# A change to a kernel

A Trainium2 kernel in raw Bass. Each change is traced through the code before it is run; then its result is given, and at the end why.

## The inputs

From the reference program:

~~~python
kernel_name = 'mk_adaln_ffn_d1_seqx_r4_bf0c65'
~~~

The reference program's inputs, by name, type and shape:

~~~text
x: float32 [32, 64, 1024]
cond_128: float32 [32, 128]
fside_S_0: float32 [64]
L0_cond_weight: float32 [64, 16, 9]
L0_cond_c_weight: float32 [64, 128]
L0_ffn_A_w: float32 [512, 1024]
L0_ffn_B_w: float32 [1024, 512]
L0_ffn_Wq_w: float32 [16, 1024]
L0_ffn_keys: float32 [64, 16]
~~~

## The kernel

This version passes the check below.

~~~python
from contextlib import ExitStack
import concourse.bass as bass
from concourse import mybir
ALU = mybir.AluOpType
ACT = mybir.ActivationFunctionType
F32 = mybir.dt.float32
F32R = mybir.dt.float32r
P = 128
TAKEN = -float(2**127)
SCALING = 2.0
NT = 16
TW = 5
NN = 4
NG = 2
CI = 16
R = 8
LB = 128
NM = LB + 1
LK = LB // 2
L = 1024
J = 512
RD = 16
JQ = J + RD
HB = JQ // 2
E = 64
RANK = 8
JC = J // P
D = 128
SMALL_CW, SMALL_C, SMALL_B, SMALL_K = 0, 64, 96, 100
SMALL = 164
def adaln_ffn(nc, x_blocks, x_rows, conv_w, a_wq, b_w, small, out):
    with ExitStack() as ctx:
        def sb(name, shape, dt=F32):
            return ctx.enter_context(nc.sbuf_tensor(name, shape, dt))
        def ps(name, shape):
            return ctx.enter_context(nc.psum_tensor(name, shape, F32))
        def sem(name):
            return ctx.enter_context(nc.semaphore(name))
        XB, XN = 3, 4
        XE, XO = NG * NN * (LK + 1), NG * NN * LK
        XS, XG = XE + XO, NN * NM
        ident = sb("ident", [P, P])
        ones = sb("ones", [P, P])
        x_blk = sb("x_blk", [P, XB, XS + 2 * XO])
        x_hi = sb("x_hi", [P, 2, 3 * XO], F32R)
        x_lo = sb("x_lo", [P, 2, 3 * XO], F32R)
        x_nat = sb("x_nat", [P, XN, L])
        b_raw = x_nat
        w_raw = sb("w_raw", [P, 2, 2, NG, P])
        w_hi = sb("w_hi", [P, 2, NG, P], F32R)
        w_lo = sb("w_lo", [P, 2, NG, P], F32R)
        ws_raw = sb("ws_raw", [P, 2, NG, P])
        ws_hi = sb("ws_hi", [P, NG, P], F32R)
        ws_lo = sb("ws_lo", [P, NG, P], F32R)
        conv_s = sb("conv_s", [P, NG, NN, LK])
        h_c = sb("h_c", [P, 2, NG, NN, LB])
        h_t = sb("h_t", [P, R, P])
        h_hi = sb("h_hi", [P, 2, R, P], F32R)
        h_lo = sb("h_lo", [P, 2, R, P], F32R)
        a_raw = sb("a_raw", [P, R, JQ])
        a_hi = sb("a_hi", [P, R, JQ], F32R)
        a_lo = sb("a_lo", [P, R, JQ], F32R)
        b_hi = sb("b_hi", [P, JC, L], F32R)
        b_lo = sb("b_lo", [P, JC, L], F32R)
        sm = sb("sm", [P, SMALL])
        cw = sb("cw", [P, 2 * NG, R, CI])
        u = sb("u", [P, 2 * NG, 32])
        z_g = sb("z_g", [P, J])
        zt_hi = sb("zt_hi", [P, 2, JC, P], F32R)
        zt_lo = sb("zt_lo", [P, 2, JC, P], F32R)
        q_s = sb("q_s", [P, P])
        q_t = sb("q_t", [P, P])
        sc = sb("sc", [P, E])
        sc_a = sb("sc_a", [P, E])
        sc_b = sb("sc_b", [P, E])
        top_a = sb("top_a", [P, 8])
        top_b = sb("top_b", [P, 8])
        neg_max = sb("neg_max", [P, 1])
        e_all = sb("e_all", [P, E])
        e_top = sb("e_top", [P, E])
        e_sum = sb("e_sum", [P, 1])
        e_inv = sb("e_inv", [P, 1])
        z_t = a_raw[:, 2, 0:J]
        zt_raw = [a_raw[:, b, 0:J].rearrange("p (tb c tl) -> p tb c tl", tb=4, c=JC) for b in range(2)]
        z_dram = nc.dram_tensor("z_dram", (4, 32, 4, P), F32, kind="Internal").ap()
        p_conv = ps("p_conv", [P, NG + 1, 512])
        p_z = ps("p_z", [P, 2, 512])
        p_out = ps("p_out", [P, 2, 512])
        p_t = ps("p_t", [P, 512])
        s_ones = sem("s_ones")
        s_iz = sem("s_iz")
        s_ident = sem("s_ident")
        s_w = [sem(f"s_w{k}") for k in range(2)]
        s_x0 = [sem(f"s_x0{g}") for g in range(NG)]
        s_x1 = [sem(f"s_x1{g}") for g in range(NG)]
        s_xb = [sem(f"s_xb{k}") for k in range(XB)]
        s_xn = [sem(f"s_xn{k}") for k in range(XN)]
        s_a = [sem(f"s_a{r}") for r in range(R)]
        s_b = [sem(f"s_b{c}") for c in range(JC)]
        s_small = sem("s_small")
        s_st = [sem(f"s_st{k}") for k in range(XN)]
        s_whi = sem("s_whi")
        s_wlo = sem("s_wlo")
        s_xhi = sem("s_xhi")
        s_xlo = sem("s_xlo")
        s_xd = sem("s_xd")
        s_ws = sem("s_ws")
        s_wshi = sem("s_wshi")
        s_wslo = sem("s_wslo")
        s_cs = sem("s_cs")
        s_cu = sem("s_cu")
        s_hw = sem("s_hw")
        s_conv = sem("s_conv")
        s_hc = sem("s_hc")
        s_tr = sem("s_tr")
        s_hhi = sem("s_hhi")
        s_hlo = sem("s_hlo")
        s_ahi = sem("s_ahi")
        s_alo = sem("s_alo")
        s_bhi = sem("s_bhi")
        s_blo = sem("s_blo")
        s_cw = sem("s_cw")
        s_up = sem("s_up")
        s_u = sem("s_u")
        s_zq = sem("s_zq")
        s_z = sem("s_z")
        s_q = sem("s_q")
        s_qz = sem("s_qz")
        s_ahd = sem("s_ahd")
        s_qtp = sem("s_qtp")
        s_qt = sem("s_qt")
        s_scp = sem("s_scp")
        s_nm = sem("s_nm")
        s_e = sem("s_e")
        s_dve = sem("s_dve")
        s_alone = sem("s_alone")
        s_zg = sem("s_zg")
        s_zt = sem("s_zt")
        s_zo = sem("s_zo")
        s_zi = sem("s_zi")
        s_zthi = sem("s_zthi")
        s_ztlo = sem("s_ztlo")
        s_out = sem("s_out")
        s_added = sem("s_added")
        block = ctx.enter_context(nc.Block())
        STEPS = 7
        A_DVE = (5, 7)
        A_ACT = tuple(r for r in range(R) if r not in A_DVE)
        def a_hi_done(r):
            return (s_ahd, A_DVE.index(r) + 1) if r in A_DVE else (s_ahi, A_ACT.index(r) + 1)
        def x_split_count(t):
            return NG * (t + 1) if t < 2 else t + 3
        def x_lo_done(t, g=NG - 1):
            return s_xlo, x_split_count(t) + (g + 1 - NG if t < 2 else 0)
        def x_part(x, t, k):
            if t < 2:
                return x[:, k * XG:(k + 1) * XG]
            return x[:, 0:XS] if t < TW else x[:, 0:3 * XO]
        def x_raw(t, k):
            return x_part(x_blk[:, t % XB] if t < TW else x_blk[:, t % XB, XE:], t, k)
        def rows_done(t, g):
            return (s_hc, NG * t + g + 1) if t < TW else (s_hw, NG * (t - TW) + g + 1)
        def conv_rows(t, g):
            if t == 0 and g == 0:
                return p_conv[:, 0:2, 0:256]
            bank = p_conv[:, NG if t == 0 else g, :] if t != 1 else p_out[:, g, :]
            return bank.rearrange("q (ab nk) -> q ab nk", ab=2)
        def z_bank(t, k):
            return (p_out if t == 1 else p_z)[:, k, :]
        def scores_at(t):
            return z_bank(t, 0)[:, HB:HB + E]
        def parts(t):
            if t == NT - 1:
                return ((p_out[:, 0, :], 0, 512), (p_out[:, 1, 0:256], 512, 768), (p_z[:, 0, 0:256], 768, 1024))
            return ((p_out[:, 0, :], 0, 512), (p_out[:, 1, :], 512, 1024))
        @block.sync
        def _(sp):
            def load_blocks(t):
                if t >= XB:
                    sp.wait_ge(s_xhi, x_split_count(t - XB))
                    sp.wait_ge(*x_lo_done(t - XB))
                sp.dma_start(x_blk[:, t % XB, 0:XS], x_blocks[t]).then_inc(s_xb[t % XB], 16)
            def load_rows(t):
                if t >= XN:
                    sp.wait_ge(s_st[t % XN], 32 * (t // XN))
                else:
                    sp.wait_ge(s_blo, t + 1)
                sp.dma_start(x_nat[:, t % XN, :], x_rows[t]).then_inc(s_xn[t % XN], 16)
            def store(t):
                for k, (_, lo, hi) in enumerate(parts(t)):
                    sp.wait_ge(s_added, 2 * t + k + 1)
                    sp.dma_start(out[t][:, lo:hi], x_nat[:, t % XN, lo:hi]).then_inc(s_st[t % XN], 16)
            sp.dma_start(w_raw[:, 0], conv_w[:, 0]).then_inc(s_w[0], 16)
            for g in range(NG):
                sp.dma_start(x_part(x_blk[:, 0], 0, g), x_part(x_blocks[0], 0, g)).then_inc(s_x0[g], 16)
            for g in range(NG):
                sp.dma_start(x_part(x_blk[:, 1], 1, g), x_part(x_blocks[1], 1, g)).then_inc(s_x1[g], 16)
            load_blocks(2)
            for r in range(R):
                sp.dma_start(a_raw[:, r, :], a_wq[:, r]).then_inc(s_a[r], 16)
            load_blocks(3)
            for c in range(JC):
                sp.dma_start(b_raw[:, c, :], b_w[:, c]).then_inc(s_b[c], 16)
            load_blocks(4)
            sp.dma_start(w_raw[:, 1], conv_w[:, 1]).then_inc(s_w[1], 16)
            def z_out(t):
                sp.wait_ge(s_zt, t + 1)
                if t >= 1:
                    sp.wait_ge(s_zi, 16 * t)
                for tb in range(4):
                    sp.dma_start(z_dram[:, :, tb, :].rearrange("q jl x -> jl q x"),
                                 z_t[32 * tb:32 * tb + 32].rearrange("p (q x) -> p q x", q=4)).then_inc(s_zo, 16)
            def z_in(t):
                sp.wait_ge(s_zo, 64 * (t + 1))
                if t >= 2:
                    sp.wait_ge(s_ztlo, t - 1)
                sp.dma_start(zt_raw[t % 2].rearrange("p tb c tl -> p (tb c tl)"),
                             z_dram.rearrange("q jl tb x -> (q jl) (tb x)")).then_inc(s_zi, 16)
            load_blocks(5)
            load_blocks(6)
            z_out(0)
            z_in(0)
            load_rows(0)
            z_out(1)
            load_rows(1)
            z_in(1)
            load_rows(2)
            load_rows(3)
            for i in range(2, NT):
                z_out(i)
                if 2 < i and i + 4 < NT:
                    load_blocks(i + 4)
                z_in(i)
                store(i - 2)
                if 1 <= i - 2 and i + 1 < NT:
                    load_rows(i + 1)
            store(NT - 2)
            store(NT - 1)
            for k in range(XN):
                last = NT - XN + k
                sp.wait_ge(s_st[k], 32 * (last // XN) + 16 * len(parts(last)))
        @block.gpsimd
        def _(pool):
            nc.gpsimd.memset(ones[:], 1.0).then_inc(s_ones, 1)
            nc.gpsimd.memset(ident[:], 0.0).then_inc(s_iz, 1)
            nc.gpsimd.memset(q_s[:], 0.0).then_inc(s_qz, 1)
            pool.wait_ge(s_iz, 1)
            nc.gpsimd.affine_select(out=ident[:], in_=ident[:], compare_op=ALU.not_equal, fill=1.0, base=0,
                                    pattern=[[-1, P]], channel_multiplier=1).then_inc(s_ident, 1)
            pool.wait_ge(s_small, 16)
            nc.gpsimd.tensor_copy(cw[:], sm[:, SMALL_CW:SMALL_CW + 64].rearrange("d (g c) -> d g c", c=CI).unsqueeze(2)
                                  .to_broadcast([P, 2 * NG, R, CI])).then_inc(s_cw, 1)
        @block.scalar
        def _(act):
            def high(dst, src, s):
                nc.scalar.activation(dst, src, ACT.Copy).then_inc(s, 1)
            def split_w(pair):
                act.wait_ge(s_w[pair], 16)
                if pair == 1:
                    act.wait_ge(s_conv, NG * 8)
                high(w_hi[:], w_raw[:, pair], s_whi)
            def split_x(t, k=0):
                if t >= 2:
                    act.wait_ge(s_conv, NG * (t - 1))
                    act.wait_ge(s_xb[t % XB], 16 * (t // XB + (t % XB == 2)))
                else:
                    act.wait_ge((s_x0, s_x1)[t][k], 16)
                if t >= TW:
                    act.wait_ge(s_xd, t - TW + 1)
                high(x_part(x_hi[:, t % 2], t, k), x_raw(t, k), s_xhi)
            def sum_w(pair):
                act.wait_ge(s_ws, pair + 1)
                if pair == 1:
                    act.wait_ge(s_conv, NG * 8)
                high(ws_hi[:], ws_raw[:, pair], s_wshi)
            def add_u(t, g):
                act.wait_ge(s_conv, NG * t + g + 1)
                if t == 0:
                    act.wait_ge(s_u, 1)
                if t >= 2:
                    act.wait_ge(s_tr, NG * (t - 2) + g + 1)
                for n in range(NN):
                    at = t % 8 * NN + n
                    last = nc.scalar.activation(h_c[:, t % 2, g, n, :].rearrange("q (ab k) -> q ab k", ab=2),
                                                conv_rows(t, g)[:, :, n * LK:(n + 1) * LK],
                                                ACT.Identity, bias=u[:, t // 8 * NG + g, at:at + 1])
                last.then_inc(s_hc, 1)
            def add_u_shared(t):
                act.wait_ge(s_cs, t - TW + 1)
                if t > TW:
                    act.wait_ge(s_hw, NG * (t - TW))
                for g in range(NG):
                    for n in range(NN):
                        at = t % 8 * NN + n
                        last = nc.scalar.activation(conv_s[:, g, n, :], p_conv[:, NG, (g * NN + n) * LK:(g * NN + n + 1) * LK],
                                                    ACT.Identity, bias=u[:, t // 8 * NG + g, at:at + 1])
                    last.then_inc(s_cu, 1)
            def split_h(t):
                act.wait_ge(s_tr, NG * (t + 1))
                if t >= 2:
                    act.wait_ge(s_z, t - 1)
                high(h_hi[:, t % 2], h_t[:], s_hhi)
            def split_a(r):
                act.wait_ge(s_a[r], 16)
                high(a_hi[:, r, :], a_raw[:, r, :], s_ahi)
            def split_b(c):
                act.wait_ge(s_b[c], 16)
                high(b_hi[:, c, :], b_raw[:, c, :], s_bhi)
            def split_z(t):
                act.wait_ge(s_zi, 16 * (t + 1))
                if t >= 2:
                    act.wait_ge(s_out, 2 * (t - 1))
                high(zt_hi[:, t % 2].rearrange("j c (tb tl) -> j c tb tl", tb=4), zt_raw[t % 2].rearrange("j tb c tl -> j c tb tl"),
                     s_zthi)
            def take_q(i):
                act.wait_ge(s_zq, i + 1)
                if i == 0:
                    act.wait_ge(s_qz, 1)
                if i >= 1:
                    act.wait_ge(s_qtp, i)
                nc.scalar.activation(q_s[:, 0:RD], z_bank(i, 1)[:, J - HB:HB], ACT.Copy).then_inc(s_q, 1)
            def copy_q(i):
                act.wait_ge(s_qtp, i + 1)
                nc.scalar.activation(q_t[:], p_t[:, 0:P], ACT.Copy).then_inc(s_qt, 1)
            def exp(i):
                act.wait_ge(s_nm, i + 1)
                nc.scalar.activation(e_all[:], sc[:], ACT.Exp, bias=neg_max[:]).then_inc(s_e, 1)
            act.dma_start(sm[:], small).then_inc(s_small, 16)
            split_w(0)
            split_x(0, 0)
            split_x(0, 1)
            split_x(1, 0)
            split_x(1, 1)
            add_u(0, 0)
            add_u(0, 1)
            split_x(2)
            split_h(0)
            for r in A_ACT:
                split_a(r)
            add_u(1, 0)
            add_u(1, 1)
            split_x(3)
            add_u(2, 0)
            add_u(2, 1)
            take_q(0)
            copy_q(0)
            split_h(1)
            add_u(3, 0)
            add_u(3, 1)
            exp(0)
            split_x(4)
            split_b(0)
            split_h(2)
            take_q(1)
            split_b(1)
            copy_q(1)
            split_b(2)
            split_b(3)
            take_q(2)
            exp(1)
            split_z(0)
            copy_q(2)
            split_h(3)
            exp(2)
            add_u(4, 0)
            add_u(4, 1)
            split_z(1)
            sum_w(0)
            split_x(5)
            split_h(4)
            for i in range(3, NT):
                take_q(i)
                copy_q(i)
                exp(i)
                if i + 2 < NT:
                    add_u_shared(i + 2)
                split_z(i - 1)
                if i == 5:
                    split_w(1)
                    sum_w(1)
                if i + 2 < NT:
                    split_h(i + 2)
                if i + 3 < NT:
                    split_x(i + 3)
            split_z(NT - 1)
        @block.tensor
        def _(pe):
            def direct(t, g, ab, k, first, last):
                w, x = ((w_hi, x_hi), (w_hi, x_lo), (w_lo, x_hi))[k]
                blocks = x[:, t % 2, g * XG:(g + 1) * XG]
                even = blocks[:, 0:NN * (LK + 1)].rearrange("p (n k) -> p n k", n=NN)
                odd = blocks[:, NN * (LK + 1):].rearrange("p (n k) -> p n k", n=NN)
                for s, half in enumerate((odd, even[:, :, 1:LK + 1]) if ab else (even[:, :, 0:LK], odd)):
                    mm = nc.tensor.matmul(conv_rows(t, g)[:, ab, :], w[:, s, g, :], half,
                                          start=first and s == 0, stop=last and s == 1)
                return mm
            def conv_direct(t, g):
                pe.wait_ge(s_xhi, x_split_count(t) + (g - 1 if t < 2 else 0))
                if t >= 3:
                    pe.wait_ge(*rows_done(t - 1, g))
                for ab in range(2):
                    direct(t, g, ab, 0, True, False)
                    direct(t, g, ab, 2, False, False)
                    pe.wait_ge(*x_lo_done(t, g))
                    mm = direct(t, g, ab, 1, False, True)
                mm.then_inc(s_conv, 1)
            def conv_first():
                pe.wait_ge(s_whi, 1)
                pe.wait_ge(s_xhi, 1)
                for ab in range(2):
                    direct(0, 0, ab, 0, True, False)
                pe.wait_ge(s_xlo, 1)
                for ab in range(2):
                    direct(0, 0, ab, 1, False, False)
                pe.wait_ge(s_wlo, 1)
                for ab in range(2):
                    mm = direct(0, 0, ab, 2, False, True)
                mm.then_inc(s_conv, 1)
                conv_direct(0, 1)
            def conv_third():
                pe.wait_ge(s_xhi, x_split_count(2))
                pe.wait_ge(*rows_done(0, 0))
                for ab in range(2):
                    for k, last in ((0, False), (2, False), (1, True)):
                        if k == 1:
                            pe.wait_ge(*x_lo_done(2))
                        for g in range(NG):
                            mm = direct(2, g, ab, k, k == 0, last)
                            if last and ab == 1:
                                mm.then_inc(s_conv, 1)
            def conv_products(t, g, dst, ws, part):
                for k, (w, x) in enumerate(((ws[0], x_hi), (ws[1], x_hi), (ws[0], x_lo))):
                    if x is x_lo:
                        pe.wait_ge(*x_lo_done(t))
                    at = (part * NG + g) * 256
                    mm = nc.tensor.matmul(dst, w, x[:, t % 2, at:at + 256], start=k == 0, stop=k == 2)
                return mm
            def conv_shared(t):
                pair = t // 8
                if t == TW or t == 8:
                    pe.wait_ge(s_wshi, pair + 1)
                    pe.wait_ge(s_wslo, pair + 1)
                    pe.wait_ge(s_whi, pair + 1)
                    pe.wait_ge(s_wlo, pair + 1)
                pe.wait_ge(s_xhi, x_split_count(t))
                if t > TW:
                    pe.wait_ge(s_cu, NG * (t - TW))
                for g in range(NG):
                    mm = conv_products(t, g, p_conv[:, NG, g * 256:(g + 1) * 256],
                                       (ws_hi[:, g, :], ws_lo[:, g, :]), 0)
                mm.then_inc(s_cs, 1)
                for g in range(NG):
                    pe.wait_ge(*rows_done(t - 1, g))
                    for ab in range(2):
                        mm = conv_products(t, g, p_conv[:, g, ab * 256:(ab + 1) * 256],
                                           (w_hi[:, ab, g, :], w_lo[:, ab, g, :]), 1 + ab)
                    mm.then_inc(s_conv, 1)
            def conv(t):
                if t >= TW:
                    conv_shared(t)
                else:
                    for g in range(NG):
                        conv_direct(t, g)
            def z_product(t, k, banks, chunks):
                if chunks[0] == 0:
                    if k == 0 and 1 in banks:
                        pe.wait_ge(s_hhi, t + 1)
                        if t == 1:
                            pe.wait_ge(s_hc, 2 * NG)
                        if t == 2:
                            pe.wait_ge(s_zg, 2)
                        if t >= 3:
                            pe.wait_ge(s_zg, 2 * t)
                    if k == 1 and 1 in banks:
                        pe.wait_ge(s_hlo, t + 1)
                h, a = ((h_hi, a_hi), (h_lo, a_hi), (h_hi, a_lo))[k]
                for r in chunks:
                    if t == 0 and k == 0:
                        pe.wait_ge(*a_hi_done(r))
                    if t == 0 and k == 2:
                        pe.wait_ge(s_alo, r + 1)
                    for b in banks:
                        mm = nc.tensor.matmul(z_bank(t, b)[:, 0:HB], h[:, t % 2, r, :], a[:, r, b * HB:(b + 1) * HB],
                                              start=k == 0 and r == 0, stop=k == 2 and r == R - 1)
                        if k == 2 and r == R - 1:
                            mm.then_inc(s_zq if b else s_z, 1)
            def turn_q(i):
                pe.wait_ge(s_q, i + 1)
                if i == 0:
                    pe.wait_ge(s_ident, 1)
                    pe.wait_ge(s_u, 1)
                if i >= 1:
                    pe.wait_ge(s_qt, i)
                nc.tensor.transpose(p_t[:, 0:P], q_s[:], ident[:]).then_inc(s_qtp, 1)
            def scores(i):
                pe.wait_ge(s_qt, i + 1)
                nc.tensor.matmul(scores_at(i), q_t[:], sm[:, SMALL_K:SMALL_K + E], start=True, stop=True).then_inc(s_scp, 1)
            def out_part(t, k):
                dst, start, stop = parts(t)[k]
                cols = slice(start, stop)
                if k == 0:
                    pe.wait_ge(s_zthi, t + 1)
                    pe.wait_ge(s_ztlo, t + 1)
                if k < 2 and t >= 1:
                    pe.wait_ge(s_added, 2 * (t - 1) + k + 1)
                if t == 0:
                    pe.wait_ge(s_zg, 4)
                for c in range(JC):
                    if t == 0 and k == 0:
                        pe.wait_ge(s_bhi, c + 1)
                    nc.tensor.matmul(dst, zt_hi[:, t % 2, c, :], b_hi[:, c, cols], start=c == 0, stop=False)
                    nc.tensor.matmul(dst, zt_lo[:, t % 2, c, :], b_hi[:, c, cols], start=False, stop=False)
                for c in range(JC):
                    if t == 0 and k == 0:
                        pe.wait_ge(s_blo, c + 1)
                    mm = nc.tensor.matmul(dst, zt_hi[:, t % 2, c, :], b_lo[:, c, cols], start=False, stop=c == JC - 1)
                mm.then_inc(s_out, 1)
            pe.wait_ge(s_ones, 1)
            for _ in range(8):
                nc.tensor.matmul(p_t[:, 0:P], ones[:], ones[:], start=True, stop=True)
            pe.wait_ge(s_cw, 1)
            for g in range(2 * NG):
                mm = nc.tensor.matmul(p_t[:, g * 32:(g + 1) * 32],
                                      cw[:, g].rearrange("d r c -> d (r c)"),
                                      sm[:, SMALL_C:SMALL_C + 32], start=True, stop=True)
            mm.then_inc(s_up, 1)
            conv_first()
            conv(1)
            conv_third()
            for k in range(3):
                z_product(0, k, (1, 0), range(R))
            conv_direct(3, 0)
            turn_q(0)
            conv_direct(3, 1)
            scores(0)
            for k in range(3):
                z_product(1, k, (1, 0), range(R))
            z_product(2, 0, (1,), range(R))
            turn_q(1)
            z_product(2, 1, (1,), range(R))
            scores(1)
            z_product(2, 2, (1,), range(R))
            z_product(2, 0, (0,), range(R))
            z_product(2, 1, (0,), range(R // 2))
            turn_q(2)
            z_product(2, 1, (0,), range(R // 2, R))
            z_product(2, 2, (0,), range(R))
            scores(2)
            conv(4)
            out_part(0, 0)
            out_part(0, 1)
            for i in range(3, NT):
                for k in range(3):
                    z_product(i, k, (1,), range(R))
                z_product(i, 0, (0,), range(R))
                z_product(i, 1, (0,), range(R // 2))
                turn_q(i)
                z_product(i, 1, (0,), range(R // 2, R))
                z_product(i, 2, (0,), range(R))
                scores(i)
                if i + 2 < NT:
                    conv(i + 2)
                out_part(i - 2, 0)
                out_part(i - 2, 1)
            out_part(NT - 2, 0)
            out_part(NT - 2, 1)
            out_part(NT - 1, 0)
            out_part(NT - 1, 1)
            out_part(NT - 1, 2)
        @block.vector
        def _(dve):
            def low(dst, src, hi, s):
                nc.vector.tensor_tensor(dst, src, hi.bitcast(F32), ALU.subtract).then_inc(s, 1)
            def split_w(pair):
                dve.wait_ge(s_whi, pair + 1)
                low(w_lo[:], w_raw[:, pair], w_hi[:], s_wlo)
            def split_x(t, k=0):
                dve.wait_ge(s_xhi, x_split_count(t) + (k - 1 if t < 2 else 0))
                low(x_part(x_lo[:, t % 2], t, k), x_raw(t, k), x_part(x_hi[:, t % 2], t, k), s_xlo)
            def sum_w(pair):
                nc.vector.tensor_tensor(ws_raw[:, pair], w_raw[:, pair, 0], w_raw[:, pair, 1], ALU.add).then_inc(s_ws, 1)
            def split_ws(pair):
                dve.wait_ge(s_wshi, pair + 1)
                low(ws_lo[:], ws_raw[:, pair], ws_hi[:], s_wslo)
            def differ(t):
                dve.wait_ge(s_xb[t % XB], 16 * (t // XB + (t % XB == 2)))
                blocks = x_blk[:, t % XB]
                even = blocks[:, 0:XE].rearrange("p (n k) -> p n k", k=LK + 1)
                odd = blocks[:, XE:XS].rearrange("p (n k) -> p n k", k=LK)
                for ab in range(2):
                    last = nc.vector.tensor_tensor(blocks[:, XS + ab * XO:XS + (ab + 1) * XO].rearrange("p (n k) -> p n k", k=LK),
                                                   even[:, :, ab:ab + LK], odd, ALU.subtract)
                last.then_inc(s_xd, 1)
            def add_shared(t, g):
                dve.wait_ge(s_conv, NG * t + g + 1)
                dve.wait_ge(s_cu, NG * (t - TW) + g + 1)
                dve.wait_ge(s_tr, NG * (t - 2) + g + 1)
                nc.vector.tensor_tensor(h_c[:, t % 2, g].rearrange("q n (ab k) -> q ab n k", ab=2),
                                        p_conv[:, g].rearrange("q (ab n k) -> q ab n k", ab=2, n=NN),
                                        conv_s[:, g].unsqueeze(1).to_broadcast([P, 2, NN, LK]),
                                        ALU.add).then_inc(s_hw, 1)
            def turn_h(t, g):
                h_rows = h_t[:].rearrange("l k (n g c) -> l n k g c", n=NN, g=NG)
                dve.wait_ge(*rows_done(t, g))
                if t >= 1 and g == 0:
                    dve.wait_ge(s_hhi, t)
                    dve.wait_ge(s_hlo, t)
                nc.vector.transpose(h_rows[:, :, :, g, :],
                                    h_c[:, t % 2, g].rearrange("q n (k c) -> q n k c", c=CI)).then_inc(s_tr, 1)
            def split_h(t):
                dve.wait_ge(s_hhi, t + 1)
                low(h_lo[:, t % 2], h_t[:], h_hi[:, t % 2], s_hlo)
            def split_a(r):
                dve.wait_ge(*a_hi_done(r))
                low(a_lo[:, r, :], a_raw[:, r, :], a_hi[:, r, :], s_alo)
            def round_a(r):
                dve.wait_ge(s_a[r], 16)
                nc.vector.tensor_copy(a_hi[:, r, :], a_raw[:, r, :]).then_inc(s_ahd, 1)
            def split_b(c):
                dve.wait_ge(s_bhi, c + 1)
                low(b_lo[:, c, :], b_raw[:, c, :], b_hi[:, c, :], s_blo)
            def split_z(t):
                dve.wait_ge(s_zthi, t + 1)
                low(zt_lo[:, t % 2].rearrange("j c (tb tl) -> j c tb tl", tb=4), zt_raw[t % 2].rearrange("j tb c tl -> j c tb tl"),
                    zt_hi[:, t % 2].rearrange("j c (tb tl) -> j c tb tl", tb=4), s_ztlo)
            def copy_scores(i):
                dve.wait_ge(s_scp, i + 1)
                nc.vector.tensor_copy(sc[:], scores_at(i)).then_inc(s_dve, 1)
            def step(i, n):
                dve.wait_ge(s_dve, STEPS * i + n)
            def step_alone(i, n):
                step(i, n)
                dve.sem_inc(s_alone, 1)
            def choose(i):
                step_alone(i, 1)
                nc.vector.max(top_a[:], sc[:]).then_inc(s_dve, 1)
                step(i, 2)
                nc.vector.tensor_scalar(neg_max[:], top_a[:, 0:1], -1.0, None, ALU.mult).then_inc(s_nm, 1)
                nc.vector.match_replace(sc_a[:], top_a[:], sc[:], TAKEN).then_inc(s_dve, 1)
                step_alone(i, 3)
                nc.vector.max(top_b[:], sc_a[:]).then_inc(s_dve, 1)
                step_alone(i, 4)
                nc.vector.match_replace(sc_b[:], top_b[:], sc_a[:], TAKEN).then_inc(s_dve, 1)
            def weigh(i):
                step(i, 5)
                dve.wait_ge(s_e, i + 1)
                nc.vector.scalar_tensor_tensor(out=e_top[:], in0=sc_b[:], scalar=TAKEN, in1=e_all[:],
                                               op0=ALU.is_equal, op1=ALU.mult, accum_out=e_sum[:]).then_inc(s_dve, 1)
                step(i, 6)
                nc.vector.reciprocal(e_inv[:], e_sum[:]).then_inc(s_dve, 1)
            def gate(i):
                step(i, 7)
                dve.wait_ge(s_z, i + 1)
                for k, lo, hi in ((1, HB, J), (0, 0, HB)):
                    es = slice(lo // RANK, hi // RANK)
                    nc.vector.scalar_tensor_tensor(
                        out=z_g[:, lo:hi].rearrange("t (e k) -> t e k", k=RANK),
                        in0=z_bank(i, k)[:, 0:hi - lo].rearrange("t (e k) -> t e k", k=RANK), scalar=e_inv[:, 0:1],
                        in1=e_top[:, es].unsqueeze(2).to_broadcast([P, es.stop - es.start, RANK]),
                        op0=ALU.mult, op1=ALU.mult).then_inc(s_zg, 1)
            def turn_z(i):
                dve.wait_ge(s_zg, 2 * (i + 1))
                if i >= 1:
                    dve.wait_ge(s_zo, 64 * i)
                nc.vector.transpose(z_t.rearrange("p (q c tl) -> p c q tl", q=4, c=JC),
                                    z_g[:].rearrange("p (c q jl) -> p c q jl", c=JC, q=4)).then_inc(s_zt, 1)
            def add(t, k):
                src, lo, hi = parts(t)[k]
                dve.wait_ge(s_out, 2 * t + k + 1)
                if k == 0:
                    dve.wait_ge(s_xn[t % XN], 16 * (t // XN + 1))
                nc.vector.scalar_tensor_tensor(out=x_nat[:, t % XN, lo:hi], in0=src, scalar=SCALING,
                                               in1=x_nat[:, t % XN, lo:hi], op0=ALU.mult, op1=ALU.add).then_inc(s_added, 1)
            split_x(0, 0)
            split_w(0)
            split_x(0, 1)
            dve.wait_ge(s_up, 1)
            nc.vector.tensor_tensor(u[:], p_t[:, 0:P].rearrange("c (g n) -> c g n", g=2 * NG),
                                    sm[:, SMALL_B:SMALL_B + 2 * NG].unsqueeze(2).to_broadcast([P, 2 * NG, 32]),
                                    ALU.add).then_inc(s_u, 1)
            split_x(1, 0)
            split_x(1, 1)
            turn_h(0, 0)
            turn_h(0, 1)
            split_x(2)
            split_h(0)
            split_a(0)
            round_a(5)
            split_a(1)
            round_a(7)
            for r in range(2, R):
                split_a(r)
            split_x(3)
            turn_h(1, 0)
            turn_h(1, 1)
            split_h(1)
            copy_scores(0)
            choose(0)
            turn_h(2, 0)
            turn_h(2, 1)
            weigh(0)
            gate(0)
            turn_z(0)
            split_h(2)
            split_x(4)
            split_b(0)
            copy_scores(1)
            choose(1)
            weigh(1)
            gate(1)
            turn_z(1)
            copy_scores(2)
            split_b(1)
            split_z(0)
            turn_h(3, 0)
            turn_h(3, 1)
            split_b(2)
            split_b(3)
            choose(2)
            split_h(3)
            weigh(2)
            gate(2)
            turn_z(2)
            sum_w(0)
            differ(5)
            split_z(1)
            turn_h(4, 0)
            turn_h(4, 1)
            split_ws(0)
            split_x(5)
            split_h(4)
            add(0, 0)
            add(0, 1)
            for i in range(3, NT):
                copy_scores(i)
                choose(i)
                if i + 3 < NT:
                    differ(i + 3)
                weigh(i)
                gate(i)
                turn_z(i)
                for g in range(NG):
                    if i + 2 < NT:
                        add_shared(i + 2, g)
                        turn_h(i + 2, g)
                split_z(i - 1)
                if i == 5:
                    split_w(1)
                    split_ws(1)
                if i + 2 < NT:
                    split_h(i + 2)
                if i + 3 < NT:
                    split_x(i + 3)
                add(i - 2, 0)
                if i == 4:
                    dve.wait_ge(s_w[1], 16)
                    sum_w(1)
                add(i - 2, 1)
            split_z(NT - 1)
            add(NT - 2, 0)
            add(NT - 2, 1)
            add(NT - 1, 0)
            add(NT - 1, 1)
            add(NT - 1, 2)
def laid_out(x, cond, bias, conv_w, cond_w, A_w, B_w, Wq_w, keys):
    import numpy as np
    padded = np.zeros((32, 64, R * NM), np.float32)
    padded[:, :, 4:4 + L] = x
    blocks = padded.reshape(8, NN, 2, NG, CI, NM, R).transpose(2, 0, 4, 6, 3, 1, 5).reshape(NT, P, NG, NN, NM)
    even, odd = blocks[..., 0::2], blocks[..., 1::2]
    by_group = np.concatenate([even.reshape(NT, P, NG, -1), odd.reshape(NT, P, NG, -1)], axis=3).reshape(NT, P, -1)
    by_kind = np.concatenate([even.reshape(NT, P, -1), odd.reshape(NT, P, -1)], axis=2)
    x_blocks = np.concatenate([by_group[:TW], by_kind[TW:]], axis=0)
    x_rows = x.reshape(8, NN, 2, 32, L).transpose(2, 0, 1, 3, 4).reshape(NT, P, L)
    w = np.zeros((CI, R, 2, 2, NG, 4, 2, CI), np.float32)
    taps = conv_w.reshape(2, NG, CI, CI, 9)
    for s in range(2):
        for p in range(R):
            for r in range(R):
                k = R * s + p - r
                if 0 <= k <= 8:
                    w[:, p, :, s, :, r % 4, r // 4, :] = taps[..., k].transpose(3, 0, 1, 2)
    w = w.reshape(P, 2, 2, NG, P)
    def chunked(m):
        return m.reshape(-1, 2, 32, 2, 2, 4).transpose(5, 2, 3, 1, 4, 0).reshape(P, R, -1)
    a = np.concatenate([chunked(A_w), chunked(Wq_w)], axis=2)
    b = B_w.T.reshape(JC, P, L).transpose(1, 0, 2)
    small = np.zeros((P, SMALL), np.float32)
    small[:, SMALL_CW:SMALL_CW + 64] = cond_w.T
    small[:, SMALL_C:SMALL_C + 32] = cond.T
    small[:, SMALL_B:SMALL_B + 2 * NG] = np.tile(bias.reshape(2 * NG, CI).T, (R, 1))
    small[0:RD, SMALL_K:SMALL_K + E] = keys.T
    return {"x_blocks": x_blocks, "x_rows": x_rows, "conv_w": w, "a_wq": a, "b_w": b, "small": small}
_INS = ["x", "cond_128", "fside_S_0", "L0_cond_weight", "L0_cond_c_weight", "L0_ffn_A_w", "L0_ffn_B_w",
        "L0_ffn_Wq_w", "L0_ffn_keys"]
def kernel(**inputs):
    import numpy as np
    import concourse.bacc as bacc
    from concourse.bass_utils import run_bass_kernel_spmd
    nc = bacc.Bacc("TRN2", target_bir_lowering=False, num_devices=1)
    arrays, args = {}, []
    for name, a in laid_out(*(np.asarray(inputs[n]) for n in _INS)).items():
        a = np.ascontiguousarray(a)
        arrays[f"in_{name}"] = a
        args.append(nc.dram_tensor(f"in_{name}", a.shape, mybir.dt.from_np(a.dtype), kind="ExternalInput").ap())
    args.append(nc.dram_tensor("out_dram", (NT, P, L), F32, kind="ExternalOutput").ap())
    adaln_ffn(nc, *args)
    r = run_bass_kernel_spmd(nc, [arrays], core_ids=[0])
    rows = r.results[0]["out_dram"].reshape(2, 8, NN, 32, L)
    return np.ascontiguousarray(rows.transpose(1, 2, 0, 3, 4).reshape(32, 64, L))
~~~

## The check

Each version is built for the chip and then run in the instruction-level simulator with its race detector on. The run must end, and the outputs must be finite and agree with the reference within bounds. A version can fail by a data race, a semaphore race, a deadlock, NaN or inf, wrong values, a read of memory that it has not written, or a refusal by the build. The simulator fills memory that was never written with NaN and refuses most reads of bytes that still belong to an earlier tile. The race detector takes semaphore waits and drains, with what follows from them, as order. Queue order serves between TensorE's matmuls and transposes, except in the row-tile case below; on another engine it does not order a compute instruction's write after an earlier compute instruction's read, whatever the distance. It also counts as data races, when nothing orders them, two engines on one PSUM bank and 32-partition quadrant, reads included; two matmuls from different row tiles of one tiling mode into one bank and quadrant; and two Pool instructions in which different Q7 cores both read or both write the same 16 partitions, the cores being counted from each operand's start partition. A wait on an engine's compute instruction covers its earlier compute instructions. Most reads of SBUF or PSUM bytes last written under another tensor's name are refused, padding included.

## Change 1, to the kernel above

~~~diff
--- before.py
+++ after.py
@@ -186,10 +186,10 @@
                 else:
                     sp.wait_ge(s_blo, t + 1)
                 sp.dma_start(x_nat[:, t % XN, :], x_rows[t]).then_inc(s_xn[t % XN], 16)
-            def store(t):
-                for k, (_, lo, hi) in enumerate(parts(t)):
-                    sp.wait_ge(s_added, 2 * t + k + 1)
-                    sp.dma_start(out[t][:, lo:hi], x_nat[:, t % XN, lo:hi]).then_inc(s_st[t % XN], 16)
+            def store(t, k):
+                _, lo, hi = parts(t)[k]
+                sp.wait_ge(s_added, 2 * t + k + 1)
+                sp.dma_start(out[t][:, lo:hi], x_nat[:, t % XN, lo:hi]).then_inc(s_st[t % XN], 16)
             sp.dma_start(w_raw[:, 0], conv_w[:, 0]).then_inc(s_w[0], 16)
             for g in range(NG):
                 sp.dma_start(x_part(x_blk[:, 0], 0, g), x_part(x_blocks[0], 0, g)).then_inc(s_x0[g], 16)
@@ -217,25 +217,31 @@
                 sp.dma_start(zt_raw[t % 2].rearrange("p tb c tl -> p (tb c tl)"),
                              z_dram.rearrange("q jl tb x -> (q jl) (tb x)")).then_inc(s_zi, 16)
             load_blocks(5)
+            load_rows(0)
             load_blocks(6)
             z_out(0)
             z_in(0)
-            load_rows(0)
+            load_rows(1)
             z_out(1)
-            load_rows(1)
             z_in(1)
             load_rows(2)
             load_rows(3)
-            for i in range(2, NT):
+            z_out(2)
+            z_in(2)
+            store(0, 0)
+            for i in range(3, NT):
+                store(i - 3, 1)
                 z_out(i)
-                if 2 < i and i + 4 < NT:
+                if i + 4 < NT:
                     load_blocks(i + 4)
                 z_in(i)
-                store(i - 2)
-                if 1 <= i - 2 and i + 1 < NT:
+                store(i - 2, 0)
+                if i + 1 < NT:
                     load_rows(i + 1)
-            store(NT - 2)
-            store(NT - 1)
+            store(NT - 3, 1)
+            for t in (NT - 2, NT - 1):
+                for k in range(len(parts(t))):
+                    store(t, k)
             for k in range(XN):
                 last = NT - XN + k
                 sp.wait_ge(s_st[k], 32 * (last // XN) + 16 * len(parts(last)))
@@ -266,7 +272,7 @@
                 else:
                     act.wait_ge((s_x0, s_x1)[t][k], 16)
                 if t >= TW:
-                    act.wait_ge(s_xd, t - TW + 1)
+                    act.wait_ge(s_xd, 2 * (t - TW + 1))
                 high(x_part(x_hi[:, t % 2], t, k), x_raw(t, k), s_xhi)
             def sum_w(pair):
                 act.wait_ge(s_ws, pair + 1)
@@ -347,26 +353,26 @@
             split_h(1)
             add_u(3, 0)
             add_u(3, 1)
+            split_x(4)
             exp(0)
-            split_x(4)
+            split_h(2)
             split_b(0)
-            split_h(2)
+            split_b(1)
             take_q(1)
-            split_b(1)
             copy_q(1)
             split_b(2)
+            exp(1)
+            take_q(2)
             split_b(3)
-            take_q(2)
-            exp(1)
-            split_z(0)
             copy_q(2)
             split_h(3)
-            exp(2)
+            split_z(0)
             add_u(4, 0)
             add_u(4, 1)
+            sum_w(0)
+            exp(2)
+            split_x(5)
             split_z(1)
-            sum_w(0)
-            split_x(5)
             split_h(4)
             for i in range(3, NT):
                 take_q(i)
@@ -374,15 +380,14 @@
                 exp(i)
                 if i + 2 < NT:
                     add_u_shared(i + 2)
-                split_z(i - 1)
+                if i + 3 < NT:
+                    split_x(i + 3)
                 if i == 5:
                     split_w(1)
                     sum_w(1)
                 if i + 2 < NT:
                     split_h(i + 2)
-                if i + 3 < NT:
-                    split_x(i + 3)
-            split_z(NT - 1)
+                split_z(i)
         @block.tensor
         def _(pe):
             def direct(t, g, ab, k, first, last):
@@ -495,7 +500,7 @@
             def scores(i):
                 pe.wait_ge(s_qt, i + 1)
                 nc.tensor.matmul(scores_at(i), q_t[:], sm[:, SMALL_K:SMALL_K + E], start=True, stop=True).then_inc(s_scp, 1)
-            def out_part(t, k):
+            def out_high(t, k):
                 dst, start, stop = parts(t)[k]
                 cols = slice(start, stop)
                 if k == 0:
@@ -510,11 +515,16 @@
                         pe.wait_ge(s_bhi, c + 1)
                     nc.tensor.matmul(dst, zt_hi[:, t % 2, c, :], b_hi[:, c, cols], start=c == 0, stop=False)
                     nc.tensor.matmul(dst, zt_lo[:, t % 2, c, :], b_hi[:, c, cols], start=False, stop=False)
+            def out_low(t, k):
+                dst, start, stop = parts(t)[k]
                 for c in range(JC):
                     if t == 0 and k == 0:
                         pe.wait_ge(s_blo, c + 1)
-                    mm = nc.tensor.matmul(dst, zt_hi[:, t % 2, c, :], b_lo[:, c, cols], start=False, stop=c == JC - 1)
+                    mm = nc.tensor.matmul(dst, zt_hi[:, t % 2, c, :], b_lo[:, c, start:stop], start=False, stop=c == JC - 1)
                 mm.then_inc(s_out, 1)
+            def out_part(t, k):
+                out_high(t, k)
+                out_low(t, k)
             pe.wait_ge(s_ones, 1)
             for _ in range(8):
                 nc.tensor.matmul(p_t[:, 0:P], ones[:], ones[:], start=True, stop=True)
@@ -547,8 +557,10 @@
             z_product(2, 2, (0,), range(R))
             scores(2)
             conv(4)
-            out_part(0, 0)
-            out_part(0, 1)
+            out_high(0, 0)
+            out_high(0, 1)
+            out_low(0, 0)
+            out_low(0, 1)
             for i in range(3, NT):
                 for k in range(3):
                     z_product(i, k, (1,), range(R))
@@ -582,15 +594,14 @@
             def split_ws(pair):
                 dve.wait_ge(s_wshi, pair + 1)
                 low(ws_lo[:], ws_raw[:, pair], ws_hi[:], s_wslo)
-            def differ(t):
-                dve.wait_ge(s_xb[t % XB], 16 * (t // XB + (t % XB == 2)))
+            def differ(t, ab):
+                if ab == 0:
+                    dve.wait_ge(s_xb[t % XB], 16 * (t // XB + (t % XB == 2)))
                 blocks = x_blk[:, t % XB]
                 even = blocks[:, 0:XE].rearrange("p (n k) -> p n k", k=LK + 1)
                 odd = blocks[:, XE:XS].rearrange("p (n k) -> p n k", k=LK)
-                for ab in range(2):
-                    last = nc.vector.tensor_tensor(blocks[:, XS + ab * XO:XS + (ab + 1) * XO].rearrange("p (n k) -> p n k", k=LK),
-                                                   even[:, :, ab:ab + LK], odd, ALU.subtract)
-                last.then_inc(s_xd, 1)
+                nc.vector.tensor_tensor(blocks[:, XS + ab * XO:XS + (ab + 1) * XO].rearrange("p (n k) -> p n k", k=LK),
+                                        even[:, :, ab:ab + LK], odd, ALU.subtract).then_inc(s_xd, 1)
             def add_shared(t, g):
                 dve.wait_ge(s_conv, NG * t + g + 1)
                 dve.wait_ge(s_cu, NG * (t - TW) + g + 1)
@@ -631,14 +642,17 @@
             def step_alone(i, n):
                 step(i, n)
                 dve.sem_inc(s_alone, 1)
-            def choose(i):
+            def top_first(i):
                 step_alone(i, 1)
                 nc.vector.max(top_a[:], sc[:]).then_inc(s_dve, 1)
+            def take_first(i):
                 step(i, 2)
                 nc.vector.tensor_scalar(neg_max[:], top_a[:, 0:1], -1.0, None, ALU.mult).then_inc(s_nm, 1)
                 nc.vector.match_replace(sc_a[:], top_a[:], sc[:], TAKEN).then_inc(s_dve, 1)
+            def top_second(i):
                 step_alone(i, 3)
                 nc.vector.max(top_b[:], sc_a[:]).then_inc(s_dve, 1)
+            def take_second(i):
                 step_alone(i, 4)
                 nc.vector.match_replace(sc_b[:], top_b[:], sc_a[:], TAKEN).then_inc(s_dve, 1)
             def weigh(i):
@@ -646,6 +660,7 @@
                 dve.wait_ge(s_e, i + 1)
                 nc.vector.scalar_tensor_tensor(out=e_top[:], in0=sc_b[:], scalar=TAKEN, in1=e_all[:],
                                                op0=ALU.is_equal, op1=ALU.mult, accum_out=e_sum[:]).then_inc(s_dve, 1)
+            def invert(i):
                 step(i, 6)
                 nc.vector.reciprocal(e_inv[:], e_sum[:]).then_inc(s_dve, 1)
             def gate(i):
@@ -695,67 +710,89 @@
             turn_h(1, 1)
             split_h(1)
             copy_scores(0)
-            choose(0)
             turn_h(2, 0)
+            top_first(0)
             turn_h(2, 1)
+            take_first(0)
+            split_h(2)
+            top_second(0)
+            split_x(4)
+            take_second(0)
+            split_b(0)
             weigh(0)
+            split_b(1)
+            invert(0)
             gate(0)
+            copy_scores(1)
             turn_z(0)
-            split_h(2)
-            split_x(4)
-            split_b(0)
-            copy_scores(1)
-            choose(1)
+            top_first(1)
+            turn_h(3, 0)
+            take_first(1)
+            turn_h(3, 1)
+            top_second(1)
+            split_h(3)
+            take_second(1)
+            split_b(2)
             weigh(1)
+            sum_w(0)
+            invert(1)
+            copy_scores(2)
             gate(1)
             turn_z(1)
-            copy_scores(2)
-            split_b(1)
+            top_first(2)
             split_z(0)
-            turn_h(3, 0)
-            turn_h(3, 1)
-            split_b(2)
+            take_first(2)
             split_b(3)
-            choose(2)
-            split_h(3)
+            top_second(2)
+            differ(5, 0)
+            take_second(2)
+            differ(5, 1)
             weigh(2)
+            split_ws(0)
+            invert(2)
+            turn_h(4, 0)
             gate(2)
+            turn_h(4, 1)
             turn_z(2)
-            sum_w(0)
-            differ(5)
-            split_z(1)
-            turn_h(4, 0)
-            turn_h(4, 1)
-            split_ws(0)
             split_x(5)
             split_h(4)
             add(0, 0)
-            add(0, 1)
+            split_z(1)
             for i in range(3, NT):
                 copy_scores(i)
-                choose(i)
                 if i + 3 < NT:
-                    differ(i + 3)
+                    differ(i + 3, 0)
+                top_first(i)
+                if i + 3 < NT:
+                    differ(i + 3, 1)
+                take_first(i)
+                add(i - 3, 1)
+                top_second(i)
+                take_second(i)
                 weigh(i)
+                invert(i)
                 gate(i)
+                if i + 2 < NT:
+                    add_shared(i + 2, 0)
                 turn_z(i)
-                for g in range(NG):
-                    if i + 2 < NT:
-                        add_shared(i + 2, g)
-                        turn_h(i + 2, g)
-                split_z(i - 1)
+                if i + 2 < NT:
+                    add_shared(i + 2, 1)
+                    turn_h(i + 2, 0)
+                    turn_h(i + 2, 1)
                 if i == 5:
                     split_w(1)
                     split_ws(1)
+                add(i - 2, 0)
                 if i + 2 < NT:
                     split_h(i + 2)
-                if i + 3 < NT:
-                    split_x(i + 3)
-                add(i - 2, 0)
                 if i == 4:
                     dve.wait_ge(s_w[1], 16)
                     sum_w(1)
-                add(i - 2, 1)
+                if i + 3 < NT:
+                    split_x(i + 3)
+                if i + 1 < NT:
+                    split_z(i)
+            add(NT - 3, 1)
             split_z(NT - 1)
             add(NT - 2, 0)
             add(NT - 2, 1)
~~~

### Trace

1. The diff in order.
- SP: `store(t, k)` stores one part. `load_rows(0)` and `load_rows(1)` move earlier, `store(i - 3, 1)` starts each trip of the loop, which now begins at 3.
- ACT `split_x`: waits `s_xd` at 2 per tile.
- ACT preamble: reordered (`split_x(4)`, `exp`, `split_h`, `split_b`, `take_q`, `split_z`, `sum_w`).
- ACT loop: `split_x(i + 3)` moves up, `split_z(i - 1)` becomes `split_z(i)` at the end, and the `split_z(NT - 1)` after the loop goes.
- PE: `out_part` is cut into `out_high` and `out_low`; tile 0 runs high, high, low, low on the two `p_out` banks.
- DVE helpers: `differ(t, ab)` gives one `s_xd` increment per half; `choose` becomes four functions, and `weigh` gives up its reciprocal to `invert`.
- DVE program: reordered. In the loop `add(i - 3, 1)` and `split_z(i)` replace `add(i - 2, 1)` and `split_z(i - 1)`.

2. `s_xd`. `differ(5, 0)` and `differ(5, 1)` give 2; ACT `split_x(5)` waits `2 * (5 - 5 + 1)` = 2. For t=6 the wait is 4, and for t=15 it is 22 of 22. Only `ab == 0` waits on `s_xb`, and the second half follows it on the same queue. The counts agree.

3. Early row loads. Does `load_rows(0)` overwrite `b_raw` chunk 0, which shares `x_nat` slot 0, too soon? It waits `s_blo` >= 1, which DVE `split_b(0)` raises after waiting `s_bhi` >= 1, so both readers are done. On the SP queue it precedes `z_out(0)`. DVE issues `split_b(0)` before `weigh(0)` and `turn_z(0)`, so no circle forms there. `load_rows(1)` needs `split_b(1)`, also before `turn_z(0)`. Closed.

4. Preamble, tile 0. ACT `exp(0)` precedes ACT `split_h(2)` and needs `s_nm` >= 1. DVE `take_first(0)` gives that before DVE `split_h(2)` waits for `s_hhi` >= 3. ACT `split_h(2)` needs `s_tr` >= 6, and both `turn_h(2, g)` precede `take_first(0)`. No circle.

5. Preamble, tile 1. DVE `split_h(3)` sits between `top_second(1)` and `take_second(1)` and waits `s_hhi` >= 4. ACT reaches `split_h(3)` after `exp(1)`, `take_q(2)`, `copy_q(2)`. `exp(1)` needs `s_nm` >= 2, given by `take_first(1)` earlier on DVE. `copy_q(2)` needs `turn_q(2)` on PE, whose `z_product(2, 0, (1,), ...)` needs `s_zg` >= 2 from `gate(0)`, earlier too. It proceeds.

6. `copy_scores(2)` comes between `invert(1)` and `gate(1)`. Does it overwrite `sc` under a reader? `weigh(1)` waited `s_dve` >= 12 and `s_e` >= 2, which cover both DVE readers and `exp(1)`. `gate(1)` waits 14, the count of `invert(1)`; `copy_scores(2)` makes 15 on the same engine, whose queue the Trainium skill's PSUM page calls strict FIFO. No waiter can see 14 without `invert(1)`.

7. PE `out_high(0, 0)` and `out_high(0, 1)` leave two groups open, but in banks `p_out[:, 0]` and `p_out[:, 1]`. The Trainium skill's PSUM page says a first matmul clears the written bits of its own bank only, so neither harms the other. The `s_blo` waits sit in `out_low(0, 0)`, before the first `b_lo` read. Closed.

8. `split_z` counts. ACT before the loop now: `split_z(0)`, `split_z(1)`. The loop starts with `for i in range(3, NT)` and ends its body with `split_z(i)`: 3, 4, ..., 15. Is `split_z(2)` issued anywhere? The old loop gave it at i=3 through `split_z(i - 1)`. In the new preamble no line names it. ACT issues tiles 0, 1, 3, ..., 15: 15 increments of `s_zthi` instead of 16.

9. DVE likewise: `split_z(0)` after `top_first(2)`, `split_z(1)` after `add(0, 0)`, then `split_z(i)` for i = 3 to 14 and `split_z(NT - 1)`. Tile 2 is missing here too. The omission is on both queues, but the waits are absolute: `dve.wait_ge(s_zthi, t + 1)`.

10. Trip i=3 by hand. DVE `copy_scores(3)`, `differ(6, 0)`, `differ(6, 1)`, `add(0, 1)` with `s_out` >= 2, `gate(3)`, `add_shared(5, g)`, `turn_h(5, g)`, `add(1, 0)` with `s_out` >= 3, `split_h(5)` and `split_x(6)` can all be met: PE runs `conv(5)`, then `out_part(1, 0)` on `s_zthi` and `s_ztlo` >= 2 and `out_part(1, 1)` on `s_added` >= 2. Then DVE `split_z(3)` waits `s_zthi` >= 4.

11. ACT, same trip: `take_q(3)`, `copy_q(3)`, `exp(3)`, `add_u_shared(5)`, `split_x(6)`, `split_h(5)`, then `split_z(3)` on `s_zi` >= 64 and `s_out` >= 4. SP `z_in(3)` needs `s_ztlo` >= 2, which tiles 0 and 1 give. So ACT runs it and raises `s_zthi` to 3. DVE needs 4.

12. Can a fourth increment come? ACT must pass trip i=4: `take_q(4)`, `copy_q(4)`, then `exp(4)`, which waits `s_nm` >= 5. Only DVE `take_first(4)` raises it to 5, and DVE issues that in trip 4, behind the blocked wait of trip 3. ACT stops at `exp(4)`; DVE stops at `s_zthi` >= 4.

13. The other queues do not help. PE in trip 4 stops at the latest at `out_part(2, 0)`, with `s_ztlo` at 2 against 3. SP stops at `store(1, 1)` on `s_added` >= 4, as `add(1, 1)` also lies in DVE trip 4. No other line increments `s_zthi`.

14. Weighing: the reorders of steps 3 to 7 hold, and no unordered access appears before the stall. The missing tile 2 split makes DVE and ACT wait on each other on every schedule, in the first loop trip. Stale `zt_hi` data never reaches an output, because the run stops first. The forecast is a hang.

Verdict before the run: it deadlocks (chance of passing: 2 in 100).

### Result

The version deadlocked.

~~~text
DeadlockException: Deadlock detected!
simulate(): machine quiescent with 9 timeline(s) still parked — deadlock:
  Core 0: DVE waits for ACT, ACT waits for DVE.
  Core 0: DVE is stuck at I-2921 (TensorTensor, kernel.py:585): s_zthi (Sem172) is 3 and must be >= 4. ACT I-560 (Activation, kernel.py:262) would add 1, but comes 15 instructions after I-540, where ACT is stuck; 11 more instructions would add to it.
  Core 0: ACT is stuck at I-540 (Activation, kernel.py:333): s_nm (Sem164) is 4 and must be >= 5. DVE I-2931 (TensorScalarPtr, kernel.py:650) would add 1, but comes 6 instructions after I-2921, where DVE is stuck; 11 more instructions would add to it.
  Core 0: SP is stuck at I-136 (DMACopy, kernel.py:192): s_added (Sem175) is 3 and must be >= 4. DVE I-2934 (TensorScalarPtr, kernel.py:687) would add 1, but comes 8 instructions after I-2921, where DVE is stuck; 29 more instructions would add to it.
  Core 0: PE is stuck at I-1416 (EventSemaphore, just before kernel.py:516): s_ztlo (Sem173) is 2 and must be >= 3. DVE I-2921 (TensorTensor, kernel.py:585) would add 1, but DVE is stuck at it; 12 more instructions would add to it.
  Core 0: PL is stuck at I-3557 (EventSemaphore, just after kernel.py:257): barrier_Pool_Activation_PE_DVE_SP_gather (Sem96) is 0 and must be >= 4. ACT I-3548 (Drain, just after kernel.py:262) would 
~~~

## Trying a fix

Steps 8 and 9 found it: tile 2 has no `split_z` on ACT or DVE, hence `s_zthi` 3 against 4, `s_ztlo` 2 against 3, and ACT's `s_nm` 4 against 5. Both queues need `split_z(2)` between tiles 1 and 3; the preamble's end matches the shifted loop.

~~~diff
--- before.py
+++ after.py
@@ -375,4 +375,5 @@
             split_z(1)
             split_h(4)
+            split_z(2)
             for i in range(3, NT):
                 take_q(i)
@@ -759,4 +760,5 @@
             add(0, 0)
             split_z(1)
+            split_z(2)
             for i in range(3, NT):
                 copy_scores(i)
~~~

Both queues now split tiles 0 to 15, so the counts reach 16. ACT `split_z(2)` needs `s_zi` >= 48, from `z_in(2)` after `turn_z(2)`, and `s_out` >= 2 from `out_low(0, 1)`; neither needs a later ACT or DVE line. That `s_out` wait also protects slot 0, and `z_in(4)` waits for `s_ztlo` >= 3. The remaining risk is an ordering fault in later trips, which the stall hid; by the counts none shows. Chance of passing: 87 in 100.

The patched version passed the check.

The run confirms that the counts now reach 16 and that the stall hid no later fault that the check finds; it tried both hunks together, and the patched version was not run on a chip. The patch cures the fault and adds no wait beyond those in `split_z`. On ACT, `take_q(3)` now queues behind `s_out` >= 2, and on DVE `copy_scores(3)` queues behind `split_z(2)`.

## Why change 1 failed

The deciding rule is that an absolute count needs every increment below it: `split_z(t)` on DVE waits for `t + 1`, so with one tile missing on ACT each later wait needs the increment of the next tile, even though DVE skips the same tile. Here that increment lies behind ACT's `exp(4)`, which itself waits for DVE; the wait for 16 could never be met, with 15 increments in all. The rule comes from the code and the message. Before the change, `split_z(i - 1)` at i=3 supplied tile 2 on both queues.

A chip would be harmed too (not run): the Trainium skill's page on debugging hangs names unsatisfiable semaphore waits as a cause of hangs.

The trace in hindsight. Steps 8 to 12 decided it and hold. The message adds a check on step 8's count: 3, then I-560 and 11 more, gives 15. Step 13's stops for PE and SP match as well.

One small slip: step 14 says DVE and ACT wait on each other "in the first loop trip". DVE is in that trip, i=3; ACT is in the second, at `exp(4)`, as step 12 has it.

The first run shows that the preamble reorders of steps 3 to 5 do not hang, since the stall comes in the loop. The patched version keeps them, along with the order of steps 6 and 7, and passed the check, race detector included.

To carry over. When a software-pipelined loop's call changes its index from `i - 1` to `i`, list the tiles that preamble, loop and tail issue on each engine, and compare the increments with the absolute wait counts. A tile dropped on both sides alike still leaves every later wait of the form `t + 1` one increment short. Such a wait hangs if the next increment depends on it, and the last one can never be met.
